# A change to a kernel

A Trainium2 kernel in raw Bass. Each change is traced through the code before it is run; then its result is given, and at the end why.

## The inputs

From the reference program:

~~~python
kernel_name = 'mk_conv_seq_d4_conv_nchw256_r2_f13dc5'
~~~

The reference program's inputs, by name, type and shape:

~~~text
x: float32 [8, 128, 32, 32]
L0_conv_qw: float32 [128, 128]
L0_conv_qb: float32 [128]
L0_conv_kw: float32 [128, 128]
L0_conv_kb: float32 [128]
L0_conv_vw: float32 [128, 128]
L0_conv_vb: float32 [128]
L0_conv_rw: float32 [128, 128]
L0_conv_rb: float32 [128]
L0_conv_c1w: float32 [128, 128, 3, 3]
L0_conv_c1b: float32 [128]
L0_conv_c2w: float32 [128, 128, 3, 3]
L0_conv_c2b: float32 [128]
L1_conv_c1_dw_w: float32 [128, 1, 3, 3]
L1_conv_c1_dw_b: float32 [128]
L1_conv_c1_pw_w: float32 [16, 128, 1, 1]
L1_conv_c1_pw_b: float32 [16]
L1_conv_c2_dw_w: float32 [128, 1, 3, 3]
L1_conv_c2_dw_b: float32 [128]
L1_conv_c2_pw_w: float32 [16, 128, 1, 1]
L1_conv_c2_pw_b: float32 [16]
L1_conv_c3_dw_w: float32 [128, 1, 3, 3]
L1_conv_c3_dw_b: float32 [128]
L1_conv_c3_pw_w: float32 [16, 128, 1, 1]
L1_conv_c3_pw_b: float32 [16]
L1_conv_co_w: float32 [128, 16, 1, 1]
L1_conv_co_b: float32 [128]
L2_conv_gn_w: float32 [128]
L2_conv_gn_b: float32 [128]
L2_conv_w_in: float32 [128, 128]
L2_conv_w_dw: float32 [64, 1, 3, 3]
L2_conv_row_wd: float32 [64, 64]
L2_conv_row_bd: float32 [64]
L2_conv_row_wv: float32 [64, 64]
L2_conv_row_bv: float32 [64]
L2_conv_col_wd: float32 [64, 64]
L2_conv_col_bd: float32 [64]
L2_conv_col_wv: float32 [64, 64]
L2_conv_col_bv: float32 [64]
L2_conv_w_out: float32 [128, 64]
L3_conv_w1: float32 [32, 128]
L3_conv_bn1_g: float32 [32]
L3_conv_bn1_b: float32 [32]
L3_conv_bn1_m: float32 [32]
L3_conv_bn1_v: float32 [32]
L3_conv_woff: float32 [27, 32, 3, 3]
L3_conv_boff: float32 [27]
L3_conv_w2: float32 [32, 32, 3, 3]
L3_conv_dcn_b: float32 [32]
L3_conv_bn2_g: float32 [32]
L3_conv_bn2_b: float32 [32]
L3_conv_bn2_m: float32 [32]
L3_conv_bn2_v: float32 [32]
L3_conv_w3: float32 [128, 32]
L3_conv_bn3_g: float32 [128]
L3_conv_bn3_b: float32 [128]
L3_conv_bn3_m: float32 [128]
L3_conv_bn3_v: float32 [128]
~~~

## The kernel

This version passes the check below. Parts that the changes do not touch are left out, as marked.

~~~python
from contextlib import ExitStack
import concourse.bass as bass
from concourse import mybir
F32 = mybir.dt.float32
F32R = mybir.dt.float32r
U32 = mybir.dt.uint32
ALU = mybir.AluOpType
ACT = mybir.ActivationFunctionType
AX_X = mybir.AxisListType.X
B, C, H, W = 8, 128, 32, 32
N = H * W
HALF = N // 2
QUARTER = N // 4
HR = H // 2
T = N // 128
R = C // 8
DIL = (1, 3, 5)
PADD = max(DIL)
CB = 32
NT = 9
QS = W + 2
QT = 11
QP = (H + 1) * QS // QT
INNER = 64
h2, w2 = H // 2, W // 2
NP = h2 * w2
EPS_L0, EPS_GN, EPS_BN = 1e-6, 1e-5, 1e-5
ROUND = float(2 ** 23)
FIELDS = [("kvqb", 3 * C), ("qw", C), ("rwT", C), ("ident", C),
          ("pwT", 3 * R), ("pwS", 3 * 96), ("dww", 27), ("dwb", 3), ("pwb", 3), ("sel", 96), ("coT", C), ("gsum", 32),
          ("winY", C), ("winG", C), ("dwk", 9), ("wd", C), ("wv", C), ("wout", C),
          ("w1T", C), ("woff", 4 * 27), ("w2T", 3 * CB), ("w3T", C), ("base", T * 18),
          ("qb", 1), ("rb", 1), ("c1b", 1), ("c2b", 1), ("gnw", 1), ("gnb", 1), ("bd", 1), ("bv", 1), ("boff", 1),
          ("bn1", 4), ("bn2", 5), ("bn3", 4)]
AT = {}
_n = 0
for _name, _len in FIELDS:
    AT[_name] = (_n, _len)
    _n += _len
WCOLS = _n
ORDER = [
    ("conv1", 1, 9, 3), ("maxrow", 2, 0, 1), ("blend", 4, 2, 1), ("offset", 3, 0, 1), ("blend", 4, 3, 1),
    ("conv1", 1, 12, 1), ("weigh", 2, 0, 1), ("conv1", 1, 13, 1), ("offset", 3, 1, 1), ("conv1", 1, 14, 1),
    ("weigh", 2, 1, 1), ("quads", 3, 0, 1), ("weigh", 2, 2, 1), ("quads", 3, 1, 1), ("weigh", 2, 3, 1),
    ("quads", 3, 2, 1), ("sample", 4, 2, 1), ("weigh", 2, 4, 1), ("sample", 4, 3, 1), ("conv1", 1, 15, 1),
    ("indices", 3, 0, 1), ("index", 3, 0, 1), ("conv1", 1, 16, 1), ("weigh", 2, 5, 1), ("conv1", 1, 17, 1),
    ("weigh", 2, 6, 1), ("blend", 4, 4, 1), ("mix", 4, 0, 1), ("conv2", 1, 0, 2), ("blend", 4, 5, 1), ("weigh", 2, 7, 1),
    ("split_x", 0, 0, 1), ("sample", 4, 4, 1), ("conv2", 1, 2, 3), ("attend", 2, 0, 1), ("conv2", 1, 5, 1),
    ("sample", 4, 5, 1), ("attend", 2, 1, 1), ("conv2", 1, 6, 2), ("blend", 4, 6, 2), ("attend", 2, 2, 1),
    ("conv2", 1, 8, 7), ("mean", 2, 0, 1), ("conv2", 1, 15, 1), ("sample", 4, 6, 1), ("variance", 2, 0, 1),
    ("conv2", 1, 16, 2), ("corners", 3, 0, 1), ("sample", 4, 7, 1), ("residual", 1, 0, 1), ("project", 2, 0, 1),
    ("keys", 0, 0, 1), ("mix", 4, 1, 1), ("keys", 0, 1, 4), ("deform", 4, 0, 1), ("keys", 0, 5, 2), ("deform", 4, 1, 1),
    ("keys", 0, 7, 1), ("depth", 2, 0, 5), ("norms", 0, 0, 1), ("taps", 1, 0, 2), ("depth", 2, 5, 2),
    ("keyvalue", 0, 0, 1), ("blend", 3, 0, 1), ("carry", 3, 0, 1), ("tapsum", 1, 0, 1), ("fold", 0, 0, 1),
    ("depth", 2, 7, 2), ("tapsum", 1, 1, 1), ("fold", 0, 1, 1), ("taps", 1, 2, 1), ("blend", 3, 1, 1),
    ("numerator", 0, 0, 3), ("deltas", 2, 0, 1), ("tapsum", 1, 2, 1), ("ratio", 0, 0, 2), ("sweep", 2, 0, 1),
    ("turn", 0, 0, 2), ("sample", 3, 0, 1), ("maxima", 1, 0, 1), ("sample", 3, 1, 1), ("scan", 2, 0, 1),
    ("resize", 2, 0, 1), ("maxima", 1, 1, 1), ("conv1", 0, 0, 2), ("maxima", 1, 2, 1), ("conv1", 0, 2, 4),
    ("hidden", 2, 0, 1), ("maxima", 1, 3, 1), ("conv1", 0, 6, 1), ("maxima", 1, 4, 1), ("conv1", 0, 7, 1),
    ("maxima", 1, 5, 1), ("conv1", 0, 8, 1), ("maxima", 1, 6, 1), ("hidden", 2, 1, 1), ("maxima", 1, 7, 1)]
LAST_LAG = 4
PARTS = 9
MC = C + 2
PHASES = ((0, 1, 2), (3, 4, 5), (6, 7))
def build(nc, x, weights, convs, table, out):
    with ExitStack() as ctx:
        def sb(name, shape, dt=F32):
            return ctx.enter_context(nc.sbuf_tensor(name, shape, dt))
        def sem(name):
            return ctx.enter_context(nc.semaphore(name))
        wt = sb("wt", [128, WCOLS])
        def w(name):
            a, n = AT[name]
            return wt[:, a:a + n]
        def vec(name, i=0, p=128):
            a, n = AT[name]
            return wt[0:p, a + i:a + i + 1]
        PA = ctx.enter_context(nc.psum_tensor("PA", [128, N], F32))
        PC = ctx.enter_context(nc.psum_tensor("PC", [128, N], F32))
        PD = ctx.enter_context(nc.psum_tensor("PD", [128, N], F32))
        PT = ctx.enter_context(nc.psum_tensor("PT", [128, HALF], F32))
        PS = ctx.enter_context(nc.psum_tensor("PS", [128, HALF], F32))
# ... lines 83 to 90 left out
        c2b1 = sb("c2b1", [128, 1])
        bns = sb("bns", [128, 3])
        bnb = sb("bnb", [128, 3])
        bnt = sb("bnt", [128, 3])
        bnr = sb("bnr", [128, 3])
        xin = sb("xin", [128, 2, N])
        xs = sb("xs", [128, 2, N], F32R)
        kvt = sb("kvt", [128, T, 1 + 2 * C])
        num = kvt[:, :, 0:MC]
        qs = sb("qs", [128, 2, C])
        sqj = sb("sqj", [128, C])
        nss = sb("nss", [128, 2, T])
        ktot = sb("ktot", [128, C])
        krn = sb("krn", [128, T])
        rden = sb("rden", [128, T])
        kv = sb("kv", [128, C + 1])
        vsr = sb("vsr", [128, C])
        qbr = sb("qbr", [128, C])
        m2 = sb("m2", [128, MC])
        m3 = sb("m3", [128, 2, MC], F32R)
        rvr = sb("rvr", [128, C])
        mb = sb("mb", [128, MC])
        attn = sb("attn", [128, 2, H + 2, W + 2], F32R)
        x1 = sb("x1", [128, H, W])
        x1p = sb("x1p", [128, 2, H, W + 2 * PADD], F32R)
        Y = sb("Y", [128, 3, H, W])
        Yf = Y[:].rearrange("p n a b -> p n (a b)")
        f1, h3 = Yf[96:128, 0], Yf[96:128, 1]
        MIXED = (slice(96, 128), slice(64, 96))
        f2 = sb("f2", [96, N], F32R)
        f3 = sb("f3", [96, N], F32R)
        f1T = sb("f1T", [128, T, 32])
        mx = sb("mx", [128, T])
        nm = sb("nm", [128, T, 65], F32R)
        E = sb("E", [128, 2, N])
        U = E[:, 0, :]
        mrd = sb("mrd", [128, T])
        mixT = sb("mixT", [128, T, 32])
        x2 = sb("x2", [128, H, W])
        work = sb("work", [128, h2 * W + 12 * NP])
        place = [0]
        def temp(cols):
            a = place[0]
            place[0] += cols
            return work[:, a:a + cols]
        def image(ap, width):
            return ap.rearrange("p (a b) -> p a b", b=width)
# ... lines 138 to 148 left out
        x3 = sb("x3", [128, H, W])
        res = sb("res", [128, N])
        S4 = sb("S4", [128, H + 2, W + 2])
        offT = sb("offT", [128, T, 27])
        quads = work[0:QP, 0:QT * 128].rearrange("p (t c) -> p t c", t=QT)
        uu = sb("uu", [128, T, 18])
        rr = sb("rr", [128, T, 18])
        u0 = rr
        wt1 = sb("wt1", [128, T, 18])
        wt0 = sb("wt0", [128, T, 18])
        gg = wt0
        ixf = sb("ixf", [128, T, 9])
        ix = [sb(f"ix{n}", [128, T * 9], U32) for n in range(2)]
        em = sb("em", [128, T, 9])
        ay = sb("ay", [128, 2, T, 9])
        wq = [sb("wq", [128, T, 9, 4])[:], w("pwS").rearrange("p (t k g) -> p t k g", t=T, k=9)]
        G = sb("G", [128, T, 9, 128])
        sm = sb("sm", [128, 2, 9 * CB])
        sT = sb("sT", [96, 3, HALF])
        TAPS = ((1, PA), (2, PC), (0, PA))
        TAPSUM = ((96, PA), (96, PC), (32, PC))
        cstage = G[:].rearrange("p t k c -> p (t k c)")[:, 0:21 * C]
        wstage = image(work[:, 0:27 * R], R)
        S = {}
        tables = [table, nc.dram_tensor("quad_table_odd", (QT * QP, 128), F32, kind="Internal").ap()]
        for n in ("w_in p_in c_in x_in0 x_in1 zeroed consts bias_ps bnv_sb bnr_sb wh_sb wl_sb init_v init_a "
                  "xh_sb xl_sb kvt_ps qs_sb qsq_sb nss_rt krn_sb kn_sb ktot_sb kv_ps kv_sb vsr_sb m2_ps rvr_sb "
                  "m3_ps m3l_sb mb_sb num_ps num_sb den_sb add_sb attn_raw turn_ps "
                  "ah_sb al_sb c1_ps hh_sb hl_sb c2_ps x1_sb x1h_sb x1l_sb "
                  "tap_ps Y_sb f_ps fh_sb fl_sb f1T_ps f1T_sb s_ps mx_sb nmh_sb nml_sb nmrow_ps nmlow_sb st_ps e_sb "
                  "pv_ps U_sb us_ps mrd_sb mixT_sb mix_ps mixed_sb co_ps x2_sb stats_sb stat_sb mu_ps dm_sb dev_sb "
                  "var_ps gnv_sb gn_rt gn_sb y0_sb yw_ps ypad_sb y1_sb es_sb y2_sb dv_ps dl_sb scan_in scan_sb ss_sb yg_sb "
                  "z_ps zp_sb up_sb upe_sb rs_sb x3_sb w1_ps s4_sb off_ps off_sb offT_ps offT_sb tab_ps quads_sb table_in "
                  "ixs wt1_sb corner_sb em_sb ix_sb wq_sb res_sb gw_sb g2_sb sm_sb tr_ps sT_sb dcn_ps h3_sb w3_ps o_sb ob_sb stored").split():
            S[n] = sem("s_" + n)
        gathered = [sem(f"s_gathered{t}") for t in range(T)]
        def rows(ap, half):
            return ap[:, half * HALF:(half + 1) * HALF]
        def pairs(buf, bank):
            if len(buf.shape) == 2:
                return buf[:].rearrange("p (h k t) -> p h k t", h=2, k=2)[:, :, bank, :]
            return buf[:].rearrange("p (h k t) n -> p h k t n", h=2, k=2)[:, :, bank, :, :]
        def wait(eng, name, value):
            if not (isinstance(value, int) and value <= 0):
                eng.wait_ge(S[name], value)
        def upto(count):
            return min(count, B) if isinstance(count, int) else count
        def run(eng, stages):
            def iteration(i):
                for name, lag, first, count in ORDER:
                    b = i - lag
                    if name in stages and not (isinstance(b, int) and not 0 <= b < B):
                        for part in range(first, first + count):
                            stages[name](b, part)
            for i in range(B + LAST_LAG):
                iteration(i)
        block = ctx.enter_context(nc.Block())
        @block.sync
        def _(sp):
            sp.dma_start(xin[:, 0, :], x[0]).then_inc(S["x_in0"], 16)
            sp.dma_start(wt[:], weights).then_inc(S["w_in"], 16)
            sp.dma_start(cstage[:, 18 * C:], convs[:, 18 * C:]).then_inc(S["p_in"], 16)
            sp.dma_start(cstage[:, 0:18 * C], convs[:, 0:18 * C]).then_inc(S["c_in"], 16)
            for i in range(B + LAST_LAG):
                if 0 < i < B:
                    if i >= 2:
                        sp.wait_ge(S["x1_sb"], 2 * (i - 1))
                    sp.dma_start(xin[:, i % 2, :], x[i]).then_inc(S[("x_in0", "x_in1")[i % 2]], 16)
                b = i - 3
                if 0 <= b < B:
                    sp.wait_ge(S["quads_sb"], 3 * b + 3)
                    if b >= 2:
                        for t in range(T):
                            sp.wait_ge(gathered[t], 144 * (b - 1))
                    sp.dma_start(tables[b % 2].rearrange("(t p) c -> p t c", p=QP), quads).then_inc(S["table_in"], 16)
                b = i - 4
                if 0 <= b < B:
                    sp.wait_ge(S["ob_sb"], b + 1)
                    sp.dma_start(out[b], res[:]).then_inc(S["stored"], 16)
            sp.wait_ge(S["stored"], 16 * B)
        @block.gpsimd
        def _(pool):
            for buf in (attn, x1p, nm):
                nc.gpsimd.memset(buf[:].bitcast(F32), 0.0).then_inc(S["zeroed"], 1)
            for buf in (Y, ypad, S4, af, ab, m2):
                nc.gpsimd.memset(buf[:], 0.0).then_inc(S["zeroed"], 1)
            nc.gpsimd.memset(ones[:], 1.0).then_inc(S["zeroed"], 1)
            nc.gpsimd.memset(mean[:], 1.0 / C).then_inc(S["zeroed"], 1)
            nc.gpsimd.memset(kvt[:], 1.0).then_inc(S["zeroed"], 1)
            def indices(b, _):
                wait(pool, "table_in", 16 * b + 16)
                wait(pool, "ix_sb", b + 1)
                for t in range(T):
                    wait(pool, "sm_sb", T * (b - 1) + t + 1)
                    for k in range(NT):
                        pool.indirect_dma_start(G[:, t, k, :], None, tables[b % 2], bass.IndirectOffsetOnAxis(
                            ap=ix[b % 2][:, NT * t + k:NT * t + k + 1], axis=0)).then_inc(gathered[t], 16)
            run(pool, {"indices": indices})
        @block.tensor
        def _(pe):
            mm = nc.tensor.matmul
            ident = w("ident")
            def product(out, lhsT, rhs, start=True, stop=True):
                for n, (i, j) in enumerate(((0, 0), (0, 1), (1, 0))):
                    m = mm(out, lhsT(i), rhs(j), start=start and n == 0, stop=stop and n == 2)
                return m
            pe.wait_ge(S["w_in"], 16)
            for i in range(3):
                m = mm(PA[0:96, i:i + 1], w("pwS")[:, i * 96:(i + 1) * 96], w("dwb")[:, i:i + 1], start=True, stop=True)
            m.then_inc(S["bias_ps"], 1)
            pe.wait_ge(S["zeroed"], 12)
            pe.wait_ge(S["init_v"], 1)
            pe.wait_ge(S["init_a"], 1)
            def keys(b, t):
                if t == 0:
                    wait(pe, "xh_sb", b + 1)
                    wait(pe, "xl_sb", b + 1)
                    wait(pe, "x1_sb", 2 * b)
                else:
                    wait(pe, "qs_sb", T * b + t - 1)
                product(PD[:, (t % 2) * HALF:(t % 2) * HALF + 3 * C], lambda i: xs[:, i, 128 * t:128 * (t + 1)],
                        lambda i: wkvq[:, i, :]).then_inc(S["kvt_ps"], 1)
            def keyvalue(b, _):
                wait(pe, "kn_sb", b + 1)
                for t in range(T):
                    mm(PD[:, 0:C + 1], kvt[:, t, 1 + C:], kvt[:, t, 0:1 + C], start=t == 0, stop=t == T - 1)
                wait(pe, "ktot_sb", b + 1)
                mm(PD[:, HALF:HALF + 1], ktot[:], ones[:, 0:1], start=True, stop=True).then_inc(S["kv_ps"], 1)
            def fold(b, part):
                if part == 0:
                    wait(pe, "kv_sb", b + 1)
                    mm(PD[:, 0:C], kv[:, 1:1 + C], w("rwT"), start=True, stop=True)
                    wait(pe, "vsr_sb", b + 1)
                    mm(PD[:, HALF:HALF + C], vsr[:], w("rwT"), start=True, stop=True).then_inc(S["m2_ps"], 1)
                else:
                    wait(pe, "rvr_sb", b + 1)
                    mm(PD[:, 0:MC], w("qw"), m2[:], start=True, stop=True)
                    mm(PD[:, HALF:HALF + MC], qbr[:], m2[:], start=True, stop=True).then_inc(S["m3_ps"], 1)
            def numerator(b, part):
                if part == 0:
                    wait(pe, "m3l_sb", b + 1)
                if part == 2:
                    wait(pe, "num_sb", 2 * b + 1)
                for n, t in enumerate(PHASES[part]):
                    c0 = (part % 2) * HALF + n * MC
                    m = product(PD[:, c0:c0 + MC], lambda i: xs[:, i, 128 * t:128 * (t + 1)], lambda i: m3[:, i, :])
                m.then_inc(S["num_ps"], 1)
            def turn(b, half):
                wait(pe, "attn_raw", 2 * b + half + 1)
                for n in range(4):
                    m = nc.tensor.transpose(rows(PD, half)[:, n * 128:(n + 1) * 128], num[:, 4 * half + n, 0:C], ident)
                m.then_inc(S["turn_ps"], 1)
            def dense(cw, part):
                half, tap = divmod(part, PARTS)
                dy, dx = divmod(tap, 3)
                return product(rows(PD, half), lambda i: cw[:, i, tap * C:(tap + 1) * C],
                               lambda i: attn[:, i, dy + HR * half:dy + HR * half + HR, dx:dx + W],
                               start=tap == 0, stop=tap == PARTS - 1)
            def conv1(b, part):
                if part == 0:
                    if isinstance(b, int) and b == 0:
                        pe.wait_ge(S["wl_sb"], 3)
                    wait(pe, "al_sb", b + 1)
                m = dense(c1, part)
                if part == 2 * PARTS - 1:
                    m.then_inc(S["c1_ps"], 1)
            def conv2(b, part):
                if part == 0:
                    wait(pe, "hl_sb", b + 1)
                m = dense(c2, part)
                if part % PARTS == PARTS - 1:
                    m.then_inc(S["c2_ps"], 1)
# ... lines 321 to 336 left out
            def tapsum(b, n):
                i, _ = TAPS[n]
                m_out, ps = TAPSUM[n]
                wait(pe, "Y_sb", 3 * b + n + 1)
                if n == 2:
                    wait(pe, "fh_sb", 3 * b + 2)
                    wait(pe, "fl_sb", 2 * b + 2)
                for half in range(2):
                    c0 = 32 * half if n == 2 else 0
                    m = mm(ps[c0:c0 + m_out, half * HALF:(half + 1) * HALF], w("sel")[0:96, 0:m_out],
                           Y[0:96, i, HR * half:HR * half + HR, :], start=True, stop=True)
                m.then_inc(S["f_ps"], 1)
            def maxima(b, t):
                if t == 0:
                    wait(pe, "fh_sb", 3 * b + 3)
                    wait(pe, "fl_sb", 2 * b + 2)
                if t >= 2:
                    wait(pe, "mx_sb", T * b + t - 1)
                for half in range(2):
                    m = mm(rows((PA, PC)[t % 2], half), f2[:, 128 * t:128 * (t + 1)], rows(f3, half), start=True, stop=True)
                m.then_inc(S["s_ps"], 1)
            def maxrow(b, _):
                wait(pe, "nml_sb", b + 1)
                for t in range(T):
                    m = mm(PC[0:65, 128 * t:128 * (t + 1)], nm[:, t, :], identr[:], start=True, stop=True)
                m.then_inc(S["nmrow_ps"], 1)
                for j in range(T):
                    m = nc.tensor.transpose(PA[:, j * 32:(j + 1) * 32], f1[:, 128 * j:128 * (j + 1)], ident[96:128, 96:128])
                m.then_inc(S["f1T_ps"], 1)
            def weigh(b, j):
                def values(j):
                    wait(pe, "e_sb", 2 * (T * b + j) + 2)
                    for q in range(4):
                        group = 64 * (q % 2) + 32 * ((j + q // 2) % 2)
                        s = slice(q * QUARTER, (q + 1) * QUARTER)
                        m = mm(PC[group:group + 32, s], f1T[:, j, :], E[:, j % 2, s], start=j < 2, stop=j >= T - 2)
                    if j == T - 1:
                        m.then_inc(S["pv_ps"], 1)
# ... lines 375 to 377 left out
                for half in range(2):
                    if j >= 1:
                        wait(pe, "e_sb", 2 * (T * b + j) + half - 1)
                    mm(rows(PA, half), f3[:, 128 * j:128 * (j + 1)], rows(f2, half), start=True, stop=True).then_inc(S["st_ps"], 1)
                if j >= 1:
                    values(j - 1)
                if j == T - 1:
                    values(j)
            def attend(b, part):
                if part == 0:
                    wait(pe, "U_sb", b + 1)
                    for t in range(T):
                        bank = t // 2 % 2
                        s = slice(64 * bank, 64 * bank + 64)
                        c0 = HALF * bank + 64 * (t // 4) + 32 * (t % 2)
                        m = mm(PA[:, c0:c0 + 32], U[s, 128 * t:128 * (t + 1)], w("gsum")[s, :], start=True, stop=True)
                    m.then_inc(S["us_ps"], 1)
                if part == 1:
# ... lines 396 to 399 left out
                if part == 2:
                    wait(pe, "mixed_sb", b + 1)
                    for half in range(2):
                        s = MIXED[half]
                        m = mm(rows(PA, half), w("coT")[s, :], rows(E[s, 1, :], half), start=True, stop=True)
                    m.then_inc(S["co_ps"], 1)
            def mean_(b, _):
                wait(pe, "stat_sb", b + 1)
                mm(PT[:, 0:1], mean[:], mv[:, 0:1], start=True, stop=True).then_inc(S["mu_ps"], 1)
            def variance(b, _):
                wait(pe, "dev_sb", b + 1)
                mm(PT[:, 1:2], mean[:], gs[:, 1:2], start=True, stop=True).then_inc(S["var_ps"], 1)
            def project(b, _):
                wait(pe, "y0_sb", b + 1)
                mm(PT[:, 0:NP], w("winY"), y0, start=True, stop=True)
                mm(PT[:, NP:2 * NP], w("winG"), y0, start=True, stop=True).then_inc(S["yw_ps"], 1)
            def deltas(b, _):
                wait(pe, "y2_sb", b + 1)
                mm(PT[:, 0:NP], w("wd"), y2, start=True, stop=True)
                mm(PT[:, NP:2 * NP], w("wv"), y2, start=True, stop=True).then_inc(S["dv_ps"], 1)
            def scan(b, _):
                wait(pe, "yg_sb", b + 1)
                mm(PT[:, 0:NP], w("wout"), yg, start=True, stop=True).then_inc(S["z_ps"], 1)
            def hidden(b, half):
                wait(pe, "x3_sb", b + 1)
                if half:
                    wait(pe, "s4_sb", 2 * b + 1)
                mm(PT[:], w("w1T"), rows(x3[:].rearrange("p a b -> p (a b)"), half), start=True, stop=True).then_inc(S["w1_ps"], 1)
            def offset(b, half):
                wait(pe, "s4_sb", 2 * b + 2)
                if half:
                    wait(pe, "off_sb", 2 * b + 1)
                first = AT["woff"][0]
                for q4 in range(4):
                    by, bx = 2 * (q4 // 2), 2 * (q4 % 2)
                    m = mm(PT[32 * q4:32 * q4 + 32, :], wt[:, first + q4 * 27:first + q4 * 27 + 32],
                           S4[:, by + HR * half:by + HR * half + HR, bx:bx + W], start=True, stop=True)
                m.then_inc(S["off_ps"], 1)
            def quads_(b, n):
                if n == 0:
                    wait(pe, "off_sb", 2 * b + 2)
                    for t in range(T):
                        m = mm(PT[:, t * 27:(t + 1) * 27], off[:, 128 * t:128 * (t + 1)], w("gsum")[:, 0:27], start=True, stop=True)
                    m.then_inc(S["offT_ps"], 1)
                    wait(pe, "offT_sb", b + 1)
                else:
                    wait(pe, "quads_sb", 3 * b + n)
                s4f = S4[:].rearrange("p a b -> p (a b)")
                for t in range(4 * n, min(4 * n + 4, QT)):
                    m = nc.tensor.transpose(PT[0:QP, (t % 4) * 128:(t % 4 + 1) * 128], s4f[:, QP * t:QP * (t + 1)], ident)
                m.then_inc(S["tab_ps"], 1)
            def sample(b, t):
                if t == 0:
                    wait(pe, "o_sb", 2 * b)
                else:
                    wait(pe, "sT_sb", T * b + t)
                if t == 4:
                    wait(pe, "h3_sb", 2 * b + 1)
                wait(pe, "sm_sb", T * b + t + 1)
                for g in range(3):
                    m = nc.tensor.transpose(PS[0:96, g * 128:(g + 1) * 128], sm[:, t % 2, g * 96:(g + 1) * 96], ident)
                m.then_inc(S["tr_ps"], 1)
            def mix(b, half):
                wait(pe, "sT_sb", T * b + 4 * half + 4)
                for g in range(3):
                    for q in range(4):
                        m = mm(PS[CB * q:CB * q + CB, 0:128], w("w2T")[0:96, g * CB:(g + 1) * CB], sT[:, g, 128 * q:128 * q + 128],
                               start=g == 0, stop=g == 2)
                m.then_inc(S["dcn_ps"], 1)
            def deform(b, half):
                wait(pe, "h3_sb", 2 * b + 2)
                if half:
                    wait(pe, "o_sb", 2 * b + 1)
                mm(PS[:], w("w3T")[96:128, :], rows(h3, half), start=True, stop=True).then_inc(S["w3_ps"], 1)
            run(pe, {"taps": taps, "keys": keys, "tapsum": tapsum, "keyvalue": keyvalue, "maxima": maxima, "fold": fold,
                     "maxrow": maxrow, "weigh": weigh, "numerator": numerator, "turn": turn, "attend": attend,
                     "conv1": conv1, "conv2": conv2, "mean": mean_, "variance": variance, "project": project,
                     "deltas": deltas, "scan": scan, "hidden": hidden, "offset": offset, "quads": quads_,
                     "sample": sample, "mix": mix, "deform": deform})
        @block.scalar
        def _(act):
            a_ = nc.scalar.activation
            act.wait_ge(S["w_in"], 16)
            a_(identr[:], w("ident"), ACT.Copy).then_inc(S["wh_sb"], 1)
            act.wait_ge(S["bnv_sb"], 3)
            a_(bnt[:], bnt[:], ACT.Sqrt).then_inc(S["bnr_sb"], 1)
            act.wait_ge(S["p_in"], 16)
            a_(wkvq[:, 0, :], cstage[:, 18 * C:21 * C], ACT.Copy).then_inc(S["wh_sb"], 1)
            act.wait_ge(S["wh_sb"], 2)
            act.wait_ge(S["init_v"], 1)
            act.wait_ge(S["zeroed"], 12)
            a_(sqj[:, 0:1], ones[:, 0:1], ACT.Copy).then_inc(S["init_a"], 1)
            def split_x(b, _):
                wait(act, ("x_in0", "x_in1")[b % 2], 16 * (b // 2) + 16)
                wait(act, "num_ps", 3 * b)
                a_(xs[:, 0, :], xin[:, b % 2, :], ACT.Copy).then_inc(S["xh_sb"], 1)
            def keys(b, t):
                wait(act, "qs_sb", T * b + t + 1)
                wait(act, "qsq_sb", T * b + t)
                a_(sqj[:], kvt[:, t, 1:1 + C], ACT.Square, accum_out=nss[:, 0, t:t + 1])
                a_(qs[:, t % 2, :], qs[:, t % 2, :], ACT.Square, accum_out=nss[:, 1, t:t + 1]).then_inc(S["qsq_sb"], 1)
            def norms(b, _):
                wait(act, "qsq_sb", T * b + T)
                nf = nss[:].rearrange("p a t -> p (a t)")
                a_(nf, nf, ACT.Sqrt).then_inc(S["nss_rt"], 1)
                if isinstance(b, int) and b == 0:
                    act.wait_ge(S["c_in"], 16)
                    for n, cw in enumerate((c1, c2)):
                        a_(cw[:, 0, :], cstage[:, n * 9 * C:(n + 1) * 9 * C], ACT.Copy).then_inc(S["wh_sb"], 1)
            def keyvalue(b, _):
                wait(act, "kv_ps", b + 1)
                a_(kv[:], PD[:, 0:C + 1], ACT.Copy).then_inc(S["kv_sb"], 1)
            def fold(b, part):
                if part == 0:
                    wait(act, "m2_ps", b + 1)
                    a_(m2[:, 0:C], PD[:, 0:C], ACT.Copy)
                    a_(rvr[:], PD[:, HALF:HALF + C], ACT.Copy).then_inc(S["rvr_sb"], 1)
                else:
                    wait(act, "m3_ps", b + 1)
                    a_(m3[:, 0, :], PD[:, 0:MC], ACT.Copy)
                    a_(mb[:], PD[:, HALF:HALF + MC], ACT.Copy).then_inc(S["mb_sb"], 1)
            def turn(b, half):
                wait(act, "turn_ps", 2 * b + half + 1)
                a_(attn[:, 0, 1 + HR * half:1 + HR * half + HR, 1:W + 1], image(rows(PD, half), W), ACT.Identity,
                   bias=vec("rb")).then_inc(S["ah_sb"], 1)
            def conv1(b, part):
                if part == 2 * PARTS - 1:
                    wait(act, "c1_ps", b + 1)
                    for half in range(2):
                        a_(attn[:, 0, 1 + HR * half:1 + HR * half + HR, 1:W + 1], image(rows(PD, half), W),
                           ACT.Identity, bias=vec("c1b")).then_inc(S["hh_sb"], 1)
            def residual(b, _):
                wait(act, "x1_sb", 2 * b + 2)
                wait(act, "tap_ps", 3 * b)
                a_(x1p[:, 0, :, PADD:PADD + W], x1[:], ACT.Copy).then_inc(S["x1h_sb"], 1)
            def taps(b, n):
                i, ps = TAPS[n]
                d = DIL[i]
                wait(act, "tap_ps", 3 * b + n + 1)
                wait(act, "f_ps", 3 * b)
                for dy in range(3):
                    s = slice(32 * dy, 32 * dy + 32)
                    to = slice(max(0, (1 - dy) * d), H + min(0, (1 - dy) * d))
                    fr = slice(max(0, (dy - 1) * d), H + min(0, (dy - 1) * d))
                    m = a_(Y[s, i, to, :], image(ps[s, :], W)[:, fr, :], ACT.Copy)
                m.then_inc(S["Y_sb"], 1)
            def tapsum(b, n):
                i, _ = TAPS[n]
                m_out, ps = TAPSUM[n]
                wait(act, "f_ps", 3 * b + n + 1)
                if n == 2:
                    for half in range(2):
                        s = slice(32 * half, 32 * half + 32)
                        m = a_(rows(f1, half), rows(ps[s, :], half), ACT.Identity, bias=fbias[s, i:i + 1])
                else:
                    m = a_((f2, f3)[n][:, :], ps[0:m_out, :], ACT.Identity, bias=fbias[0:m_out, i:i + 1])
                m.then_inc(S["fh_sb"], 1)
            def maxrow(b, _):
                wait(act, "nmrow_ps", b + 1)
                a_(f2[0:1, :], PC[0:1, :], ACT.Copy)
                wait(act, "f1T_ps", b + 1)
                a_(f1T[:].rearrange("p a b -> p (a b)"), PA[:, 0:T * 32], ACT.Copy).then_inc(S["f1T_sb"], 1)
            def weigh(b, j):
                for half in range(2):
                    wait(act, "st_ps", 2 * (T * b + j) + half + 1)
                    a_(rows(E[:, j % 2, :], half), rows(PA, half), ACT.Exp).then_inc(S["e_sb"], 1)
            def attend(b, part):
                if part == 0:
                    wait(act, "pv_ps", b + 1)
                    a_(U, PC[:], ACT.Copy).then_inc(S["U_sb"], 1)
                if part == 1:
                    wait(act, "mix_ps", b + 1)
                    for half in range(2):
                        m = a_(rows(E[MIXED[half], 1, :], half), rows(PC[0:32, :], half), ACT.Copy)
                    m.then_inc(S["mixed_sb"], 1)
            def variance(b, _):
                wait(act, "gnv_sb", b + 1)
                a_(gs[:, 7:8], gs[:, 7:8], ACT.Sqrt).then_inc(S["gn_rt"], 1)
            def project(b, _):
                wait(act, "yw_ps", b + 1)
                yw = image(PT[:, 0:NP], w2)
                a_(ypad[0:INNER, 1:h2 + 1, 1:w2 + 1], yw[0:INNER], ACT.Copy)
                a_(ypad[INNER:128, 1:w2 + 1, 1:h2 + 1], yw[INNER:128].rearrange("p a b -> p b a"), ACT.Copy)\
                    .then_inc(S["ypad_sb"], 1)
                a_(gate, PT[:, NP:2 * NP], ACT.Sigmoid)
            def deltas(b, _):
                wait(act, "y1_sb", 9 * b + 9)
                a_(es, y1, ACT.Sigmoid).then_inc(S["es_sb"], 1)
                wait(act, "dv_ps", b + 1)
                a_(dl, PT[:, 0:NP], ACT.Sigmoid, bias=vec("bd")).then_inc(S["dl_sb"], 1)
            def scan(b, _):
                wait(act, "z_ps", b + 1)
                z = image(PT[:, 0:NP], w2)
                for dst, src in ((slice(1, w2 + 1), slice(0, w2)), (slice(0, 1), slice(0, 1)),
                                 (slice(w2 + 1, w2 + 2), slice(w2 - 1, w2))):
                    m = a_(zp[:, :, dst], z[:, :, src], ACT.Copy, scale=1.0 / 64)
                m.then_inc(S["zp_sb"], 1)
            def hidden(b, half):
                wait(act, "w1_ps", 2 * b + half + 1)
                for g in range(4):
                    dy, dx = divmod(g, 2)
                    s = slice(32 * g, 32 * g + 32)
                    y = 1 - dy + HR * half
                    m = a_(S4[s, y:y + HR, 1 - dx:W + 1 - dx], image(PT[s, :], W), ACT.Relu, scale=bns[s, 0:1],
                           bias=bnb[s, 0:1])
                m.then_inc(S["s4_sb"], 1)
            def offset(b, half):
                wait(act, "off_ps", 2 * b + half + 1)
                a_(rows(off, half), PT[:], ACT.Identity, bias=vec("boff")).then_inc(S["off_sb"], 1)
            def quads_(b, n):
                wait(act, "tab_ps", 3 * b + n + 1)
                first, last = 4 * n, min(4 * n + 4, QT)
                a_(quads[:, first:last, :].rearrange("p a b -> p (a b)"), PT[0:QP, 0:(last - first) * 128],
                   ACT.Copy).then_inc(S["quads_sb"], 1)
            def indices(b, _):
                wait(act, "offT_sb", b + 1)
                a_(em[:], offT[:, :, 18:27], ACT.Sigmoid).then_inc(S["em_sb"], 1)
            def carry(b, _):
                wait(act, "x3_sb", b + 1)
                wait(act, "stored", 16 * b)
                a_(res[:], x3[:].rearrange("p a b -> p (a b)"), ACT.Copy).then_inc(S["res_sb"], 1)
            def sample(b, t):
                wait(act, "tr_ps", T * b + t + 1)
                if t in (0, 4):
                    wait(act, "dcn_ps", 2 * b + t // 4)
                a_(sT[:, :, 128 * (t % 4):128 * (t % 4 + 1)], PS[0:96, 0:384].rearrange("p (g n) -> p g n", g=3), ACT.Copy)\
                    .then_inc(S["sT_sb"], 1)
            def mix(b, half):
                wait(act, "dcn_ps", 2 * b + half + 1)
                for q in range(4):
                    s = slice(CB * q, CB * q + CB)
                    m = a_(rows(h3, half)[:, 128 * q:128 * q + 128], PS[s, 0:128], ACT.Relu, scale=bns[s, 1:2], bias=bnb[s, 1:2])
                m.then_inc(S["h3_sb"], 1)
            def deform(b, half):
                if half:
                    wait(act, "o_sb", 2 * b + 2)
                    a_(res[:], res[:], ACT.Relu, bias=bnb[:, 2:3]).then_inc(S["ob_sb"], 1)
            run(act, {"split_x": split_x, "keys": keys, "norms": norms, "keyvalue": keyvalue, "fold": fold, "turn": turn,
                      "conv1": conv1, "residual": residual, "taps": taps, "tapsum": tapsum,
                      "maxrow": maxrow, "weigh": weigh, "attend": attend, "variance": variance, "project": project,
                      "deltas": deltas, "scan": scan, "hidden": hidden, "offset": offset, "quads": quads_,
                      "indices": indices, "carry": carry, "sample": sample, "mix": mix, "deform": deform})
        @block.vector
        def _(dve):
            v = nc.vector
            def low(out, value, high):
                return v.tensor_tensor(out, value, high.bitcast(F32), ALU.subtract)
            dve.wait_ge(S["w_in"], 16)
            bn_names = ("bn1", "bn2", "bn3")
            for i, name in enumerate(bn_names):
                v.tensor_scalar(bnt[:, i:i + 1], vec(name, 3), EPS_BN, None, ALU.add).then_inc(S["bnv_sb"], 1)
            pwT = w("pwT").rearrange("p (i r) -> p i r", i=3)
            dww = w("dww").rearrange("p (i t) -> p i t", i=3)
            for i in range(3):
                v.tensor_tensor(wstage[:, 9 * i:9 * i + 9, :], pwT[:, i:i + 1, :].to_broadcast([128, 9, R]),
# ... lines 655 to 668 left out
            for i, name in enumerate(bn_names):
                v.tensor_tensor(bns[:, i:i + 1], bnr[:, i:i + 1], vec(name, 0), ALU.mult).then_inc(S["consts"], 1)
                if i == 1:
                    v.tensor_tensor(bnt[:, 1:2], vec(name, 4), vec(name, 2), ALU.subtract).then_inc(S["consts"], 1)
                else:
                    v.tensor_scalar(bnt[:, i:i + 1], vec(name, 2), -1.0, None, ALU.mult).then_inc(S["consts"], 1)
                dve.wait_ge(S["consts"], 12 + 3 * i)
                v.scalar_tensor_tensor(bnb[:, i:i + 1], bnt[:, i:i + 1], bns[:, i:i + 1], vec(name, 1),
                                       ALU.mult, ALU.add).then_inc(S["consts"], 1)
            v.tensor_scalar(c2b1[:], vec("c2b"), 1.0, None, ALU.add).then_inc(S["consts"], 1)
# ... lines 679 to 684 left out
            v.memset(gs[:], 0.0).then_inc(S["init_v"], 1)
            def split_x(b, _):
                wait(dve, "xh_sb", b + 1)
                low(xs[:, 1, :], xin[:, b % 2, :], xs[:, 0, :]).then_inc(S["xl_sb"], 1)
            def keys(b, t):
                if t == 0:
                    wait(dve, "turn_ps", 2 * b)
                wait(dve, "kvt_ps", T * b + t + 1)
                ps = PD[:, (t % 2) * HALF:(t % 2) * HALF + 3 * C]
                v.tensor_tensor(kvt[:, t, 1:], ps[:, 0:2 * C], w("kvqb")[:, 0:2 * C], ALU.add)
                wait(dve, "qsq_sb", T * b + t - 1)
                v.tensor_tensor(qs[:, t % 2, :], ps[:, 2 * C:3 * C], w("kvqb")[:, 2 * C:3 * C], ALU.add).then_inc(S["qs_sb"], 1)
            def norms(b, _):
                v.memset(kvt[:, :, 0:1], 1.0)
                wait(dve, "nss_rt", b + 1)
                v.reciprocal(krn[:], nss[:, 0, :]).then_inc(S["krn_sb"], 1)
                wait(dve, "krn_sb", b + 1)
                v.tensor_tensor(kvt[:, :, 1:1 + C], kvt[:, :, 1:1 + C], krn[:].unsqueeze(2).to_broadcast([128, T, C]), ALU.mult)\
                    .then_inc(S["kn_sb"], 1)
            def keyvalue(b, _):
                if isinstance(b, int) and b == 0:
                    for n, cw in enumerate((c1, c2)):
                        dve.wait_ge(S["wh_sb"], 3 + n)
                        low(cw[:, 1, :], cstage[:, n * 9 * C:(n + 1) * 9 * C], cw[:, 0, :]).then_inc(S["wl_sb"], 1)
                wait(dve, "kn_sb", b + 1)
                v.tensor_reduce(ktot[:], kvt[:, :, 1:1 + C].rearrange("p t k -> p k t"), AX_X, ALU.add).then_inc(S["ktot_sb"], 1)
                wait(dve, "kv_ps", b + 1)
                v.tensor_copy(m2[:, C:C + 1], PD[:, HALF:HALF + 1])
                wait(dve, "kv_sb", b + 1)
                v.tensor_scalar(vsr[:], ones[:], kv[:, 0:1], None, ALU.mult).then_inc(S["vsr_sb"], 1)
            def fold(b, part):
                if part == 1:
                    wait(dve, "mb_sb", b + 1)
                    low(m3[:, 1, :], PD[:, 0:MC], m3[:, 0, :]).then_inc(S["m3l_sb"], 1)
# ... lines 719 to 733 left out
            def ratio(b, half):
                tiles = slice(4 * half, 4 * half + 4)
                for t in range(4 * half, 4 * half + 4):
                    m = v.scalar_tensor_tensor(num[:, t, 0:C], rvr[:], nss[:, 1, t:t + 1], num[:, t, 0:C], ALU.mult, ALU.add)
                m.then_inc(S["add_sb"], 1)
                wait(dve, "add_sb", 2 * b + half + 1)
                v.tensor_tensor(num[:, tiles, 0:C], num[:, tiles, 0:C], rden[:, tiles].unsqueeze(2).to_broadcast([128, 4, C]),
                                ALU.mult).then_inc(S["attn_raw"], 1)
            def turn(b, half):
                wait(dve, "ah_sb", 2 * b + half + 1)
                s = slice(1 + HR * half, 1 + HR * half + HR)
                m = v.scalar_tensor_tensor(attn[:, 1, s, 1:W + 1], image(rows(PD, half), W), vec("rb"),
                                           attn[:, 0, s, 1:W + 1].bitcast(F32), ALU.add, ALU.subtract)
                if half:
                    m.then_inc(S["al_sb"], 1)
            def conv1(b, part):
                if part == 2 * PARTS - 1:
                    for half in range(2):
                        s = slice(1 + HR * half, 1 + HR * half + HR)
                        wait(dve, "hh_sb", 2 * b + half + 1)
                        m = v.scalar_tensor_tensor(attn[:, 1, s, 1:W + 1], image(rows(PD, half), W), vec("c1b"),
                                                   attn[:, 0, s, 1:W + 1].bitcast(F32), ALU.add, ALU.subtract)
                    m.then_inc(S["hl_sb"], 1)
            def conv2(b, part):
                if part % PARTS == PARTS - 1:
                    half = part // PARTS
                    s = slice(HR * half, HR * half + HR)
                    xh = image(rows(xin[:, b % 2, :], half), W)
                    if half == 0:
                        wait(dve, "x2_sb", b)
                        wait(dve, "x1h_sb", b)
                    wait(dve, "c2_ps", 2 * b + half + 1)
                    v.scalar_tensor_tensor(x1[:, s, :], image(rows(PD, half), W), c2b1[:, 0:1], xh, ALU.add, ALU.mult)\
                        .then_inc(S["x1_sb"], 1)
            def residual(b, _):
                wait(dve, "x1h_sb", b + 1)
                low(x1p[:, 1, :, PADD:PADD + W], x1[:], x1p[:, 0, :, PADD:PADD + W]).then_inc(S["x1l_sb"], 1)
            def tapsum(b, n):
                if n == 2:
                    return
                i, _ = TAPS[n]
                m_out, ps = TAPSUM[n]
                f, s = ((f2, slice(64, 96)), (f3, slice(32, 64)))[n]
                wait(dve, "fh_sb", 3 * b + n + 1)
                v.scalar_tensor_tensor(f[s, :], ps[s, :], fbias[s, i:i + 1], f[s, :].bitcast(F32), ALU.add, ALU.subtract)\
                    .then_inc(S["fl_sb"], 1)
            def maxima(b, t):
                wait(dve, "s_ps", T * b + t + 1)
                v.tensor_reduce(mx[:, t:t + 1], (PA, PC)[t % 2][:], AX_X, ALU.max).then_inc(S["mx_sb"], 1)
                if t == T - 1:
                    wait(dve, "mx_sb", T * (b + 1))
                    v.tensor_scalar(nm[:, :, 0], mx[:], -1.0, None, ALU.mult).then_inc(S["nmh_sb"], 1)
                    wait(dve, "nmh_sb", b + 1)
                    v.scalar_tensor_tensor(nm[:, :, 64], mx[:], -1.0, nm[:, :, 0].bitcast(F32), ALU.mult, ALU.subtract)\
                        .then_inc(S["nml_sb"], 1)
            def maxrow(b, _):
                wait(dve, "nmrow_ps", b + 1)
                v.tensor_copy(f2[64:65, :], PC[64:65, :]).then_inc(S["nmlow_sb"], 1)
            def attend(b, part):
                if part == 0:
                    wait(dve, "us_ps", b + 1)
# ... lines 795 to 836 left out
            def depth(b, tap):
                src = ypad[:, tap // 3:tap // 3 + h2, tap % 3:tap % 3 + w2]
                if tap == 0:
                    wait(dve, "ypad_sb", b + 1)
                    v.tensor_scalar(image(y1, w2), src, vec("dwk", 0), None, ALU.mult).then_inc(S["y1_sb"], 1)
                else:
                    wait(dve, "y1_sb", 9 * b + tap)
                    v.scalar_tensor_tensor(image(y1, w2), src, vec("dwk", tap), image(y1, w2), ALU.mult, ALU.add)\
                        .then_inc(S["y1_sb"], 1)
            def deltas(b, _):
                wait(dve, "es_sb", b + 1)
                v.tensor_tensor(y2, y1, es, ALU.mult).then_inc(S["y2_sb"], 1)
# ... lines 849 to 909 left out
            def index(b, _):
                wait(dve, "ixs", 7 * b + 7)
                v.tensor_copy(ix[b % 2][:], ixf[:].rearrange("p a b -> p (a b)")).then_inc(S["ix_sb"], 1)
            def corners(b, _):
                wait(dve, "wq_sb", 2 * b + 2)
                for g in range(4):
                    wx = (wt0, wt1)[g % 2]
                    m = v.tensor_tensor(wq[b % 2][:, :, :, g], ay[:, g // 2], wx[:, :, 1:18:2], ALU.mult)
                m.then_inc(S["corner_sb"], 1)
            def blend(b, t):
# ... lines 920 to 922 left out
                Gt = G[:, t].rearrange("p k (g c) -> p k g c", g=4)
                v.tensor_tensor(Gt, Gt, wq[b % 2][:, t].unsqueeze(3).to_broadcast([128, 9, 4, CB]), ALU.mult).then_inc(S["gw_sb"], 1)
                wait(dve, "gw_sb", T * b + t + 1)
                v.tensor_tensor(G[:, t, :, 0:64], G[:, t, :, 0:64], G[:, t, :, 64:128], ALU.add).then_inc(S["g2_sb"], 1)
# ... lines 927 to 929 left out
                v.tensor_tensor(sm[:, t % 2].rearrange("p (k c) -> p k c", k=9), G[:, t, :, 0:32], G[:, t, :, 32:64],
                                ALU.add).then_inc(S["sm_sb"], 1)
            def deform(b, half):
                wait(dve, "res_sb", b + 1)
                wait(dve, "w3_ps", 2 * b + half + 1)
                v.scalar_tensor_tensor(rows(res, half), PS[:], bns[:, 2:3], rows(res, half), ALU.mult, ALU.add)\
                    .then_inc(S["o_sb"], 1)
            run(dve, {"split_x": split_x, "keys": keys, "norms": norms, "keyvalue": keyvalue, "fold": fold,
                      "numerator": numerator, "ratio": ratio, "turn": turn, "conv1": conv1, "conv2": conv2, "residual": residual,
# ... lines 939 to 941 left out
def _columns(i, np):
    f = np.float32
    def full(a, rows=None):
        a = np.asarray(a, f)
        a = a.reshape(a.shape[0], -1)
        z = np.zeros((128, a.shape[1]), f)
        z[:a.shape[0]] = a
        return z
    def four(a):
        return np.concatenate([a] * 4, axis=0)
# ... lines 952 to 1017 left out
def kernel(**inputs):
# ... lines 1019 to 1025 left out
    dx = nc.dram_tensor("in_x", x.shape, F32, kind="ExternalInput").ap()
    dw = nc.dram_tensor("in_weights", weights.shape, F32, kind="ExternalInput").ap()
# ... lines 1028 to 1030 left out
    dc = nc.dram_tensor("in_convs", convs.shape, F32, kind="ExternalInput").ap()
    table = nc.dram_tensor("quad_table", (QT * QP, 128), F32, kind="Internal").ap()
    do = nc.dram_tensor("out_x", (B, C, N), F32, kind="ExternalOutput").ap()
# ... lines 1034 to 1037 left out
~~~

## The check

Each version is built for the chip and then run in the instruction-level simulator with its race detector on. The run must end, and the outputs must be finite and agree with the reference within bounds. A version can fail by a data race, a semaphore race, a deadlock, NaN or inf, wrong values, a read of memory that it has not written, or a refusal by the build. The simulator fills memory that was never written with NaN and refuses most reads of bytes that still belong to an earlier tile.

## Change 1, to the kernel above

~~~diff
--- before.py
+++ after.py
@@ -45,11 +45,11 @@
     ("quads", 3, 2, 1), ("sample", 4, 2, 1), ("weigh", 2, 4, 1), ("sample", 4, 3, 1), ("conv1", 1, 15, 1),
     ("indices", 3, 0, 1), ("index", 3, 0, 1), ("conv1", 1, 16, 1), ("weigh", 2, 5, 1), ("conv1", 1, 17, 1),
     ("weigh", 2, 6, 1), ("blend", 4, 4, 1), ("mix", 4, 0, 1), ("conv2", 1, 0, 2), ("blend", 4, 5, 1), ("weigh", 2, 7, 1),
-    ("split_x", 0, 0, 1), ("sample", 4, 4, 1), ("conv2", 1, 2, 3), ("attend", 2, 0, 1), ("conv2", 1, 5, 1),
+    ("split_x", 0, 0, 1), ("deform", 4, 0, 1), ("sample", 4, 4, 1), ("conv2", 1, 2, 3), ("attend", 2, 0, 1), ("conv2", 1, 5, 1),
     ("sample", 4, 5, 1), ("attend", 2, 1, 1), ("conv2", 1, 6, 2), ("blend", 4, 6, 2), ("attend", 2, 2, 1),
     ("conv2", 1, 8, 7), ("mean", 2, 0, 1), ("conv2", 1, 15, 1), ("sample", 4, 6, 1), ("variance", 2, 0, 1),
     ("conv2", 1, 16, 2), ("corners", 3, 0, 1), ("sample", 4, 7, 1), ("residual", 1, 0, 1), ("project", 2, 0, 1),
-    ("keys", 0, 0, 1), ("mix", 4, 1, 1), ("keys", 0, 1, 4), ("deform", 4, 0, 1), ("keys", 0, 5, 2), ("deform", 4, 1, 1),
+    ("keys", 0, 0, 1), ("mix", 4, 1, 1), ("keys", 0, 1, 4), ("keys", 0, 5, 2), ("deform", 4, 1, 1),
     ("keys", 0, 7, 1), ("depth", 2, 0, 5), ("norms", 0, 0, 1), ("taps", 1, 0, 2), ("depth", 2, 5, 2),
     ("keyvalue", 0, 0, 1), ("blend", 3, 0, 1), ("carry", 3, 0, 1), ("tapsum", 1, 0, 1), ("fold", 0, 0, 1),
     ("depth", 2, 7, 2), ("tapsum", 1, 1, 1), ("fold", 0, 1, 1), ("taps", 1, 2, 1), ("blend", 3, 1, 1),
@@ -115,7 +115,7 @@
         x1p = sb("x1p", [128, 2, H, W + 2 * PADD], F32R)
         Y = sb("Y", [128, 3, H, W])
         Yf = Y[:].rearrange("p n a b -> p n (a b)")
-        f1, h3 = Yf[96:128, 0], Yf[96:128, 1]
+        f1 = Yf[96:128, 0]
         MIXED = (slice(96, 128), slice(64, 96))
         f2 = sb("f2", [96, N], F32R)
         f3 = sb("f3", [96, N], F32R)
@@ -165,6 +165,7 @@
         G = sb("G", [128, T, 9, 128])
         sm = sb("sm", [128, 2, 9 * CB])
         sT = sb("sT", [96, 3, HALF])
+        h3 = sb("h3", [128, 2, 128])
         TAPS = ((1, PA), (2, PC), (0, PA))
         TAPSUM = ((96, PA), (96, PC), (32, PC))
         cstage = G[:].rearrange("p t k c -> p (t k c)")[:, 0:21 * C]
@@ -209,23 +210,23 @@
             sp.dma_start(wt[:], weights).then_inc(S["w_in"], 16)
             sp.dma_start(cstage[:, 18 * C:], convs[:, 18 * C:]).then_inc(S["p_in"], 16)
             sp.dma_start(cstage[:, 0:18 * C], convs[:, 0:18 * C]).then_inc(S["c_in"], 16)
-            for i in range(B + LAST_LAG):
-                if 0 < i < B:
-                    if i >= 2:
-                        sp.wait_ge(S["x1_sb"], 2 * (i - 1))
-                    sp.dma_start(xin[:, i % 2, :], x[i]).then_inc(S[("x_in0", "x_in1")[i % 2]], 16)
-                b = i - 3
-                if 0 <= b < B:
+            sp.dma_start(xin[:, 1, :], x[1]).then_inc(S["x_in1"], 16)
+            def residual(b, _):
+                if b + 2 < B:
+                    sp.wait_ge(S["x1_sb"], 2 * b + 2)
+                    sp.dma_start(xin[:, b % 2, :], x[b + 2]).then_inc(S[("x_in0", "x_in1")[b % 2]], 16)
+            def quads_(b, n):
+                if n == 2:
                     sp.wait_ge(S["quads_sb"], 3 * b + 3)
                     if b >= 2:
                         for t in range(T):
                             sp.wait_ge(gathered[t], 144 * (b - 1))
                     sp.dma_start(tables[b % 2].rearrange("(t p) c -> p t c", p=QP), quads).then_inc(S["table_in"], 16)
-                b = i - 4
-                if 0 <= b < B:
-                    sp.wait_ge(S["ob_sb"], b + 1)
-                    sp.dma_start(out[b], res[:]).then_inc(S["stored"], 16)
-            sp.wait_ge(S["stored"], 16 * B)
+            def deform(b, half):
+                sp.wait_ge(S["ob_sb"], 2 * b + half + 1)
+                sp.dma_start(rows(out[b], half), rows(res, half)).then_inc(S["stored"], 16)
+            run(sp, {"residual": residual, "quads": quads_, "deform": deform})
+            sp.wait_ge(S["stored"], 32 * B)
         @block.gpsimd
         def _(pool):
             for buf in (attn, x1p, nm):
@@ -454,7 +455,7 @@
                 else:
                     wait(pe, "sT_sb", T * b + t)
                 if t == 4:
-                    wait(pe, "h3_sb", 2 * b + 1)
+                    wait(pe, "o_sb", 2 * b + 1)
                 wait(pe, "sm_sb", T * b + t + 1)
                 for g in range(3):
                     m = nc.tensor.transpose(PS[0:96, g * 128:(g + 1) * 128], sm[:, t % 2, g * 96:(g + 1) * 96], ident)
@@ -467,10 +468,11 @@
                                start=g == 0, stop=g == 2)
                 m.then_inc(S["dcn_ps"], 1)
             def deform(b, half):
-                wait(pe, "h3_sb", 2 * b + 2)
-                if half:
-                    wait(pe, "o_sb", 2 * b + 1)
-                mm(PS[:], w("w3T")[96:128, :], rows(h3, half), start=True, stop=True).then_inc(S["w3_ps"], 1)
+                wait(pe, "h3_sb", 2 * b + half + 1)
+                for q in range(4):
+                    s = slice(CB * q, CB * q + CB)
+                    m = mm(PS[:, 128 * q:128 * q + 128], w("w3T")[s, :], h3[s, half, :], start=True, stop=True)
+                m.then_inc(S["w3_ps"], 1)
             run(pe, {"taps": taps, "keys": keys, "tapsum": tapsum, "keyvalue": keyvalue, "maxima": maxima, "fold": fold,
                      "maxrow": maxrow, "weigh": weigh, "numerator": numerator, "turn": turn, "attend": attend,
                      "conv1": conv1, "conv2": conv2, "mean": mean_, "variance": variance, "project": project,
@@ -480,6 +482,8 @@
         def _(act):
             a_ = nc.scalar.activation
             act.wait_ge(S["w_in"], 16)
+            for q in range(3):
+                a_(w("w3T")[CB * q:CB * q + CB, :], w("w3T")[96:128, :], ACT.Copy)
             a_(identr[:], w("ident"), ACT.Copy).then_inc(S["wh_sb"], 1)
             act.wait_ge(S["bnv_sb"], 3)
             a_(bnt[:], bnt[:], ACT.Sqrt).then_inc(S["bnr_sb"], 1)
@@ -616,7 +620,7 @@
                 a_(em[:], offT[:, :, 18:27], ACT.Sigmoid).then_inc(S["em_sb"], 1)
             def carry(b, _):
                 wait(act, "x3_sb", b + 1)
-                wait(act, "stored", 16 * b)
+                wait(act, "stored", 32 * b)
                 a_(res[:], x3[:].rearrange("p a b -> p (a b)"), ACT.Copy).then_inc(S["res_sb"], 1)
             def sample(b, t):
                 wait(act, "tr_ps", T * b + t + 1)
@@ -626,14 +630,10 @@
                     .then_inc(S["sT_sb"], 1)
             def mix(b, half):
                 wait(act, "dcn_ps", 2 * b + half + 1)
-                for q in range(4):
-                    s = slice(CB * q, CB * q + CB)
-                    m = a_(rows(h3, half)[:, 128 * q:128 * q + 128], PS[s, 0:128], ACT.Relu, scale=bns[s, 1:2], bias=bnb[s, 1:2])
-                m.then_inc(S["h3_sb"], 1)
+                a_(h3[:, half, :], PS[:, 0:128], ACT.Relu, scale=bns[:, 1:2], bias=bnb[:, 1:2]).then_inc(S["h3_sb"], 1)
             def deform(b, half):
-                if half:
-                    wait(act, "o_sb", 2 * b + 2)
-                    a_(res[:], res[:], ACT.Relu, bias=bnb[:, 2:3]).then_inc(S["ob_sb"], 1)
+                wait(act, "o_sb", 2 * b + half + 1)
+                a_(rows(res, half), rows(res, half), ACT.Relu, bias=bnb[:, 2:3]).then_inc(S["ob_sb"], 1)
             run(act, {"split_x": split_x, "keys": keys, "norms": norms, "keyvalue": keyvalue, "fold": fold, "turn": turn,
                       "conv1": conv1, "residual": residual, "taps": taps, "tapsum": tapsum,
                       "maxrow": maxrow, "weigh": weigh, "attend": attend, "variance": variance, "project": project,
~~~

### Trace

1. Hunks in order.
 - `ORDER`: `("deform", 4, 0, 1)` moves from between two `keys` groups to just before `("sample", 4, 4, 1)`.
 - `h3` stops being `Yf[96:128, 1]` and becomes `sb("h3", [128, 2, 128])`, 1 KiB per partition.
 - Sync queue: the explicit loop becomes `run(sp, ...)` with `residual`, `quads_` and `deform`. `x[1]` is preloaded. `res` is stored in halves, so `stored` counts 32 per batch.
 - PE `sample`, t == 4: waits on `o_sb` instead of `h3_sb`.
 - PE `deform`: one K=32 matmul over 512 columns becomes four K=32 matmuls at partitions 32q, writing `PS[:, 128q:128q+128]`.
 - ACT: three start-up copies replicate rows 96:128 of `w3T`.
 - ACT `carry` waits for 32*b; `mix` becomes one activation; `deform` runs per half, with `ob_sb` counting two per batch.

2. Order of the moved stage. For lag 4 the iteration now runs blend 2, blend 3, sample 2, sample 3, blend 4, mix 0, blend 5, deform 0, sample 4, sample 5, blend 6, blend 7, sample 6, sample 7, mix 1, deform 1. Can deform 0 starve?
 - PE `deform(b,0)` waits for `h3_sb` 2b+1, raised by ACT `mix(b,0)`, which needs `dcn_ps` 2b+1 from PE `mix(b,0)`. All stand earlier in the order.
 - DVE needs `res_sb` b+1, from `carry` one iteration earlier, and `w3_ps` 2b+1.
 - ACT `deform(b,0)` needs `o_sb` 2b+1. Between lie `weigh` 7 and `split_x`, whose printed feeders also come earlier.
 No cycle appears in the printed lines. The head of `weigh` and the waits of `blend` are left out.

3. Sync queue, by hand.
 - Before the loop it loads x[0] and x[1]. At i=1, `residual(0)` waits for `x1_sb` 2 and loads x[2] into slot 0. At i=7, `residual(6)` has b+2 = 8, so nothing loads.
 - `split_x(2)` runs at i=2 and waits for `x_in0` 32, reached by the load issued at i=1.
 - Is slot b%2 still being read? `x1_sb` 2b+2 follows both DVE reads of `xin` in `conv2`. ACT's `split_x` read precedes them through `xh_sb`.
 - `quads_` keeps its old waits: batch 2 waits for 144 on each `gathered[t]`, nine gathers of 16.
 - In one iteration the order is quads, deform 0, residual, deform 1. `table_in` is thus issued before the store waits, and the next x is needed only in the following iteration.
 The sync queue does not block a producer it depends on.

4. Stores and `res`. ACT `deform(b,half)` follows `o_sb` 2b+half+1 and raises `ob_sb` to 2b+half+1; the store waits for that same value. For b=0 these are 1 and 2; for b=7 they are 15 and 16. Could two stores on one semaphore satisfy a wait early? The waits are 32*b and 32*B, the whole sum of every store issued by then, and the next store cannot come before `carry`. A partial count therefore cannot pass. DVE writing half 1 while half 0 is being stored touches other columns.

5. `w3T` replicas. The three copies read rows 96:128 and write 0:32, 32:64 and 64:96 after `w_in`. PE first reads them after `h3_sb`, raised by a much later ACT instruction; the Trainium skill describes the ScalarE queue as strict FIFO. `offset` reads 32 columns from a 27-column field, but its overrun at q4=3 is 5 columns into `w2T`, not `w3T`. The bytes are written before use.

6. New `h3`. The single activation writes 128 partitions by 128 columns from `PS[:, 0:128]`; partition block q holds pixel block q, as the four former copies laid out along columns. `bns[:, 1:2]` supplies the same rows as the former slices. Overwriting `h3[:, half]` in batch b+1 waits for `dcn_ps`, from a PE instruction after the old `deform` matmuls, and the skill has MATMULs complete in program order. Values agree: each q multiplies a replica of the same 32 weight rows. The growth is small and the SBUF total cannot be formed from the printed lines.

7. PS between engines. `sample(b,4)` waits for `o_sb` 2b+1, so DVE has read PS. Mix 1 waits for `sT_sb` 8b+8. Deform 1 waits for `h3_sb` 2b+2, after ACT's read. `sample(b+1,0)` waits for `o_sb` 2b+2. PE against ACT and DVE is ordered.

8. PE against itself in `deform`. PS is [128, 512] fp32, that is 2 KiB per partition, exactly one bank. For half 0:
 - q=0: rows 0:32, row tile 0, writes columns 0:128 on all four quadrants.
 - q=1: rows 32:64, row tile 32, columns 128:256, same bank and quadrants.
 - q=2 and q=3: row tiles 64 and 96, same bank and quadrants.
 Does anything stand between them? The loop is `m = mm(PS[:, 128 * q:128 * q + 128], w("w3T")[s, :], h3[s, half, :], start=True, stop=True)` with no wait inside, and only the last `m` increments `w3_ps`.

9. Does PE queue order close that? The skill's page on TensorE says matmuls in distinct row groups run concurrently, about 4 ns apart. Its PSUM page says different row tiles cannot access one PSUM bank at once, that software must synchronize them, and that such writes raise `PSUM_COLLISION` from 4 fp32 columns up. Here each writes 128 columns. Completion in program order does not stop the four streams overlapping, and disjoint columns do not help, since the collision is per bank and quadrant.

10. Comparison with printed code. `attend` part 0 uses 64-row tiles, with `c0 = HALF * bank + ...` giving each row half its own bank. Part 2 pairs rows 96:128 with one bank of PA and 64:96 with the other. `mix` uses K=96 with outputs at different partitions: column tiles, which may share a bank. The former `deform` used a single row tile. The new loop alone, among the printed lines, puts several row tiles in one bank back to back.

11. `start=True` on each q clears the bank's bits but not its data, and each group is a single matmul to separate columns, so on serial execution the values stand.

12. Weighing. Slots, counts, stores, replicas and the order close on printed lines. What remains is four unsynchronized row tiles writing the one bank of PS in `deform(0,0)`, first met at iteration 4. The forecast is a PSUM bank conflict reported as a race; the doubt is whether the detector treats PE row tiles as concurrent.

Verdict before the run: it fails with a data race (chance of passing: 24 in 100).

### Result

The version failed with a data race.

~~~text
PsumBankConflict: PSUM bank conflict (core 0): PE WRITE(PS) and the earlier PE WRITE(PS) both use PSUM bank 7, partitions 0-31, and nothing orders them: the earlier instruction is PE instruction #1162 and engine PE is only synchronized with PE instructions through #1153. PSUM collision: two Tensor Engine matmuls from different row tiles (stationary operands at SBUF partitions 0 and 32, tiling mode 32x128) write the same PSUM bank quadrant (partitions 0-127 and 0-127) without ordering. The PE array runs different row tiles of one tiling mode concurrently; on trn2 this is NRT error 1004 (PSUM_COLLISION) at 4 or more fp32 columns per matmul and silently wrong sums at 1-2 columns.
Prior Instruction I-3406 :  PE Matmult wait:S[s_h3_sb]>=1 out=[dt.float32@PS_set:[[512, 128], [1, 128]]] in=[dt.float32@h3_set:[[256, 32], [1, 128]], dt.float32@wt_set+2374:[[2668, 32], [1, 128]]] start_tensor_calc=True stop_tensor_calc=True tile_size=(32, 128) tile_position=(0, 0) 
Current Instruction I-3407 :  PE Matmult out=[dt.float32@PS_set+128:[[512, 128], [1, 128]]] in=[dt.float32@h3_set+8192:[[256, 32], [1, 128]], dt.float32@wt_set+87750:[[2668, 32], [1, 128]]] start_tensor_calc=True stop_tensor_calc=True tile_size=(32, 128) tile_position=(32, 0) 
~~~

## Trying a fix

Steps 8 and 9 found this fault. I-3406 and I-3407 are q=0 and q=1 of PE `deform(0,0)`: row tiles 0 and 32, bank 7. The repair must make every later q wait for its predecessor's completion, since queue order alone is insufficient.

~~~diff
--- before.py
+++ after.py
@@ -472,6 +472,6 @@
                 for q in range(4):
                     s = slice(CB * q, CB * q + CB)
-                    m = mm(PS[:, 128 * q:128 * q + 128], w("w3T")[s, :], h3[s, half, :], start=True, stop=True)
-                m.then_inc(S["w3_ps"], 1)
+                    wait(pe, "w3_ps", 8 * b + 4 * half + q)
+                    mm(PS[:, 128 * q:128 * q + 128], w("w3T")[s, :], h3[s, half, :], start=True, stop=True).then_inc(S["w3_ps"], 1)
             run(pe, {"taps": taps, "keys": keys, "tapsum": tapsum, "keyvalue": keyvalue, "maxima": maxima, "fold": fold,
                      "maxrow": maxrow, "weigh": weigh, "numerator": numerator, "turn": turn, "attend": attend,
@@ -932,5 +932,5 @@
             def deform(b, half):
                 wait(dve, "res_sb", b + 1)
-                wait(dve, "w3_ps", 2 * b + half + 1)
+                wait(dve, "w3_ps", 8 * b + 4 * half + 4)
                 v.scalar_tensor_tensor(rows(res, half), PS[:], bns[:, 2:3], rows(res, half), ALU.mult, ALU.add)\
                     .then_inc(S["o_sb"], 1)
~~~

Each matmul now raises `w3_ps`, and the next row tile waits for that completion, so no two share the bank in flight. The count becomes 8 per batch: DVE waits for 4 and 8 in batch 0, and for 64 at the last half. No wait needs a later increment. A fault hidden behind the first stop, in the moved stage or the half stores, is the remaining risk; steps 2 to 7 make it small. Chance of passing: 87 in 100.

The patched version passed the check.

The pass confirms that a completion wait between row tiles closes the fault, and that the moved stage, the half stores and the single-activation `mix` hold beside it; the patched version was not run on a chip. It cures the fault but gives up the overlap of the four row tiles in `deform`. The wait at q=0 adds no needed order. A wait is one repair and not the only one, as the try had it: row tiles that write different banks need none. The printed lines show no other place to mend.

## Why change 1 failed

The deciding rule is in the Trainium skill's PSUM page: different row tiles may not access one bank at once, and software must order them. Before the change, one K=32 matmul in one row tile filled all 512 columns, so no second row tile existed. The fault is real on a chip too: that page measured error 1004 at 4 or more columns. This kernel on a chip: not run.

The trace in hindsight. The forecast was right. Steps 8 and 9 decided it. Recounted: `w3T` starts at column 2374, and 87750 - 2374 = 85376 = 32 * 2668, so the second matmul's weights do start at partition 32; the overrun in step 5 is 81 + 32 - 108 = 5 columns. The result settles step 12's doubt, since the checker does treat row tiles as concurrent. Step 2 rests partly on the left-out heads of `weigh` and `blend`, as it says; the patched version keeps the moved stage and passes.

To carry over. When matmuls take their operands from different row tiles of one tiling mode, check that their outputs share no 32-partition quadrant of a PSUM bank, or that a wait for the earlier matmul's completion or an explicit drain of TensorE stands between them; disjoint columns of one bank and the order of the TensorE queue are not enough.
